# A change to a kernel

A Trainium2 kernel in raw Bass. Each change is traced through the code before it is run; then its result is given, and at the end why.

## The inputs

The reference program's inputs, by name, type and shape:

~~~text
x: float32 [2, 2048, 512]
cond_2048: float32 [2, 1024]
mask_BxSx1_fk1: float32 [2, 2048, 1]
L0_cond_ln_w: float32 [512]
L0_cond_ln_b: float32 [512]
L0_cond_Wq: float32 [512, 512]
L0_cond_bq: float32 [512]
L0_cond_Wk: float32 [512, 512]
L0_cond_bk: float32 [512]
L0_cond_Wv: float32 [512, 512]
L0_cond_bv: float32 [512]
L0_cond_W_emb: float32 [1024, 1024]
L0_cond_b_emb: float32 [1024]
L0_cond_ln2_w: float32 [512]
L0_cond_ln2_b: float32 [512]
L0_cond_W_out: float32 [512, 512]
L0_cond_b_out: float32 [512]
~~~

## The kernel

This version passes the check below. Parts that the changes do not touch are left out, as marked.

~~~python
from contextlib import ExitStack
import concourse.bass as bass
from concourse import mybir
F32 = mybir.dt.float32
F32R = mybir.dt.float32r
U32 = mybir.dt.uint32
I32 = mybir.dt.int32
ALU = mybir.AluOpType
ACT = mybir.ActivationFunctionType
AX_X = mybir.AxisListType.X
P = 128
EPS = 1e-5
# ... lines 13 to 15 left out
STAT_STEPS = 20
def cond_linear_attention(nc, x, cond, mask, ln_w, ln_b, wq, bq, wk, bk, wv, bv, w_emb, b_emb,
                          ln2_w, ln2_b, w_out, b_out, out):
    B, S, D = x.shape
    TE = cond.shape[1]
    DH = 64
    NB = D // P
    C = 4 * P
    NT = C // P
    NC = S // C
    NTE = TE // P
    H = D // DH
    YW = P + 2
    YS = 2 * P
# ... lines 30 to 33 left out
    LNW, LNB, BK, LN2W, LN2B, BEMB = 0, NB, 2 * NB, 3 * NB, 4 * NB, 5 * NB
    COND = BEMB + 2 * NB
    ROWS = COND + B * NTE
    FIRST = BK
    with ExitStack() as ctx:
        def sb(name, shape, dt=F32):
            return ctx.enter_context(nc.sbuf_tensor(name, shape, dt))
        def sem(name):
            return ctx.enter_context(nc.semaphore(name))
        ps = ctx.enter_context(nc.psum_tensor("ps", [P, 8, 512], F32))
        A, BB = 0, 4
        wk_hi, wk_lo = sb("wk_hi", [P, NB, D], F32R), sb("wk_lo", [P, NB, D], F32R)
        wq_hi, wq_lo = sb("wq_hi", [P, NB, D], F32R), sb("wq_lo", [P, NB, D], F32R)
        wo_hi, wo_lo = sb("wo_hi", [P, NB, D], F32R), sb("wo_lo", [P, NB, D], F32R)
# ... lines 48 to 54 stand in the diff
        semb_t = sb("semb_t", [P, B * NTE])
        emb_cols = sb("emb_cols", [P, B, 2 * NB])
        ab = sb("ab", [P, B, 2, NB])
        x_in = sb("x_in", [P, NT, D])
        z = sb("z", [P, NT, D])
        z_hi, z_lo = sb("z_hi", [P, NT, D], F32R), sb("z_lo", [P, NT, D], F32R)
        zT_hi, zT_lo = sb("zT_hi", [P, NB, C], F32R), sb("zT_lo", [P, NB, C], F32R)
        mrow, pen = sb("mrow", [P, C]), sb("pen", [P, C])
        pen_bias = sb("pen_bias", [P, 2, C])
# ... lines 64 to 67 left out
        qs = sb("qs", [P, 2, D])
        qmax = sb("qmax", [P, 2, H])
        eq = sb("eq", [P, NC * NT, D])
        g_acc = sb("g_acc", [P, NB, D])
        att = sb("att", [P, NB, YW])
        kmax, kmax_new, nmax, dmax, alpha = (sb(n, [P, NB]) for n in ("kmax", "kmax_new", "nmax", "dmax", "alpha"))
        zs, zs_new = sb("zs", [P, 2, NB]), sb("zs_new", [P, 2, NB])
        rz = sb("rz", [P, NB])
        def stat_tiles(n):
            return {"raw": sb(n + "_raw", [P, NT, 6]), "mv": sb(n + "_mv", [P, NT, 2]),
                    "v": sb(n + "_v", [P, NT]), "bits": sb(n + "_bits", [P, NT], U32),
                    "y": sb(n + "_y", [P, NT], I32), "a": sb(n + "_a", [P, NT]),
                    "b": sb(n + "_b", [P, NT]), "r": sb(n + "_r", [P, NT]),
                    "shift": sb(n + "_shift", [P, NT])}
        xst, yst = stat_tiles("xst"), [stat_tiles("yst0"), stat_tiles("yst1")]
        go = sb("go", [P, 1])
        res = sb("res", [P, NT, D])
        rec = sb("rec", [P, 2, H])
        gT = res[:]
        def eqT(g):
            return g_acc[:] if g == NC + 1 else z[:]
        y = [ekTm[:], x_in[:], ekTm[:], ekTm[:]]
        hT = [(ek_hi[:], ek_lo[:]), (z_hi[:], z_lo[:])]
        u = [kT[:, 0, :], kT[:, 1, :], qs[:, 0, :], qs[:, 1, :]]
        th = [ekT[:, 0, :], ekT[:, 1, :], pen_bias[:, 0, :], pen_bias[:, 1, :]]
        wemb = [kT[:, 0, :], kT[:, 1, :], ekT[:, 0, :], ekT[:, 1, :], pen_bias[:, 0, :], pen_bias[:, 1, :]] + \
            [x_in[:, t, :] for t in range(NT)]
# ... lines 95 to 105 stand in the diff
            ek_ps ek_hi_ok ek_lo_ok g_ps g_ok q_ps q_sum q_max q_shift q_exp reset_ok
            rz_ok gT_ps gT_ok att_ps att_step
            eqT_ps eqT_ok y_ps y_rec y_ok ystat y_norm yn_ok ynT_ps u_ok th_ok h_ok h_hi_ok h_lo_ok
            o_ps o_ok res_b""".split()
# ... lines 110 to 113 left out
        def blk(t, n):
            return t[:, n * P:(n + 1) * P]
        block = ctx.enter_context(nc.Block())
        @block.sync
        def _(sp):
            def load_x(i):
                sp.dma_start(x_in[:], x_tok[:, bass.ts(i, NT), :]).then_inc(s["x_ok"], 16)
            def load_mask(i):
                sp.dma_start(mrow[:], mask_row[0:1, bass.ts(i, C)].broadcast_to([P, C])).then_inc(s["mask_ok"], 16)
            def load_res(g, t):
                sp.dma_start(res[:, t, :], x_tok[:, NT * g + t, :]).then_inc(res_in[t], 16)
# ... lines 125 to 128 left out
            def next_x(i):
                sp.wait_ge(s["z_ok"], NT * i + NT)
# ... lines 131 to 134 left out
            for v, at in ((ln_w, LNW), (ln_b, LNB)):
                sp.dma_start(ln_rows[at:at + NB, :], v.rearrange("(c p) -> c p", p=P)).then_inc(s["ln_in"], 16)
            for v, at in ((bk, BK), (ln2_w, LN2W), (ln2_b, LN2B), (b_emb, BEMB)):
                n = v.shape[0] // P
                sp.dma_start(vec_rows[at - FIRST:at - FIRST + n, :], v.rearrange("(c p) -> c p", p=P)).then_inc(s["vec_in"], 16)
            sp.dma_start(vec_rows[COND - FIRST:, :], cond.rearrange("b (t p) -> (b t) p", p=P)).then_inc(s["vec_in"], 16)
            load_mask(0)
            for v, to in ((bq, bq_all), (bv, bv_all), (b_out, bo_all)):
                sp.dma_start(to[:], v.rearrange("(o d) -> o d", o=1).broadcast_to([P, D])).then_inc(s["bias_in"], 16)
            sp.dma_start(wo_raw, w_out.rearrange("(c p) n -> p c n", p=P)).then_inc(s["wo_in"], 16)
            for b in range(B):
# ... lines 146 to 152 left out
                if b == 0:
                    sp.wait_ge(s["k_masked"], NB * NC)
                    sp.wait_ge(s["z_ok"], NT * NC)
# ... lines 156 to 162 left out
                for g in range(i0, i0 + NC):
                    for t in range(NT):
                        sp.wait_ge(s["o_ok"], NT * g + t + 1)
                        sp.dma_start(out_tok[:, NT * g + t, :], res[:, t, :]).then_inc(stored[t], 16)
# ... lines 167 to 178 left out
            for t in range(NT):
                sp.wait_ge(stored[t], 16 * B * NC)
        @block.scalar
        def _(act):
            def copy(o, i, done, scale=1.0):
                act.activation(o, i, ACT.Copy, scale=scale).then_inc(s[done], 1)
            def ln_weight(f):
                return cols[:, LNW + f:LNW + f + 1]
            act.dma_start(x_in[:], x_tok[:, 0:NT, :]).then_inc(s["x_ok"], 16)
            for w, raw, done in ((wk, wk_raw, "wk_in"), (wq, wq_raw, "wq_in"), (wv, wv_raw, "wv_in")):
                act.dma_start(raw, w.rearrange("(c p) n -> p c n", p=P)).then_inc(s[done], 16)
            def normalise_x(i, z_read=False):
                act.wait_ge(s["x_norm"], i + 1)
                if z_read:
                    act.wait_ge(s["z_hi_ok"], NT * i)
                for t in range(NT):
                    if z_read:
                        act.wait_ge(s["z_lo_ok"], NT * (i - 1) + t + 1)
                    act.activation(z[:, t, :], x_in[:, t, :], ACT.Identity, bias=xst["shift"][:, t:t + 1],
                                   scale=xst["r"][:, t:t + 1]).then_inc(s["z_ok"], 1)
# ... lines 199 to 206 left out
            def k_phase(i):
                def pen_with_bias(j):
                    if j < 2:
                        act.wait_ge(s["pen_ok"], i + 1)
                    else:
                        act.wait_ge(s["k_max"], NB * i + j - 1)
                    act.activation(pen_bias[:, j % 2, :], pen[:], ACT.Identity,
                                   bias=cols[:, BK + j:BK + j + 1]).then_inc(s["penb_ok"], 1)
                def exp_k(j):
                    act.wait_ge(s["k_nmax"], NB * i + j + 1)
                    if j >= 2:
                        act.wait_ge(s["k_masked"], NB * i + j - 1)
                    act.activation(ekT[:, j % 2, :], kT[:, j % 2, :], ACT.Exp, bias=nmax[:, j:j + 1],
                                   accum_out=zs_new[:, 0, j:j + 1]).then_inc(s["k_exp"], 1)
                pen_with_bias(0)
                pen_with_bias(1)
                exp_k(0)
                pen_with_bias(2)
                exp_k(1)
                pen_with_bias(3)
                exp_k(2)
                exp_k(3)
            def exp_q(i, c, t):
                act.wait_ge(s["q_shift"], NT * i + t + 1)
                to = eq[:, c * NT + t, :] if isinstance(c, int) else \
                    eq[:, bass.ds(c * NT + t, 1), :].rearrange("p o d -> p (o d)")
                act.activation(to, qs[:, t % 2, :], ACT.Exp).then_inc(s["q_exp"], 1)
# ... lines 234 to 237 left out
            def phase1(i, c, first, last):
                if first:
                    z_high(i)
                    k_phase(i)
                    normalise_x(i + 1, z_read=True)
                else:
                    k_phase(i)
                    act.wait_ge(s["g_ps"], NB * i)
                    z_high(i)
                act.wait_ge(s["k_shift"], i + 1)
                act.activation(alpha[:], dmax[:], ACT.Exp).then_inc(s["k_alpha"], 1)
                exp_q(i, c, 0)
                if last:
                    ek_high(i)
                    exp_q(i, c, 1)
                else:
                    if not first:
                        normalise_x(i + 1, z_read=True)
                    exp_q(i, c, 1)
                    exp_q(i, c, 2)
                    zT_high(i + 1, BB)
                    exp_q(i, c, 3)
                    ek_high(i)
            def turn_q(g):
                for j in range(NB):
                    act.wait_ge(s["eqT_ps"], NB * g + j + 1)
                    copy(eqT(g)[:, j, :], ps[:, BB + j, :], "eqT_ok")
            def normalise_y(g):
                act.wait_ge(s["y_norm"], g + 1)
                for t in range(NT):
                    y_t = y[g % NC][:, t, :]
                    act.activation(y_t, y_t, ACT.Identity, bias=yst[g % 2]["shift"][:, t:t + 1],
                                   scale=yst[g % 2]["r"][:, t:t + 1]).then_inc(s["yn_ok"], 1)
            def scale_shift(b, g):
                act.wait_ge(s["ab_step"], 3 * B)
                for f in range(NB):
                    act.wait_ge(s["ynT_ps"], NB * g + f + 1)
                    act.activation(u[f], ps[:, BB + f, :], ACT.Identity, bias=ab[:, b, 1, f:f + 1],
                                   scale=ab[:, b, 0, f:f + 1]).then_inc(s["u_ok"], 1)
                for f in range(NB):
                    act.wait_ge(s["u_ok"], NB * g + f + 1)
# ... lines 279 to 281 left out
            def h_high(g):
                for f in range(NB):
                    act.wait_ge(s["h_ok"], NB * g + f + 1)
                    copy(hT[g % 2][0][:, f, :], th[f], "h_hi_ok")
            act.wait_ge(s["cols_ok"], 1)
            act.wait_ge(s["wk_in"], 16)
            for f in range(NB):
# ... lines 289 to 297 stand in the diff
                phase1(i0, 0, True, False)
                if b == 0:
                    act.activation(semb_t[:], cols[:, COND:ROWS], ACT.Tanh, scale=0.5).then_inc(s["sig_ok"], 1)
# ... lines 301 to 307 stand in the diff
                    phase1(i0 + c, c, False, False)
                phase1(i0 + NC - 1, NC - 1, False, True)
                act.wait_ge(s["z_hi_ok"], NT * (i0 + NC))
                act.wait_ge(s["z_lo_ok"], NT * (i0 + NC))
                turn_q(i0)
                act.wait_ge(s["wo_lo_ok"], NB)
# ... lines 314 to 316 left out
                for f in range(NB):
                    act.wait_ge(s["gT_ps"], NB * b + f + 1)
                    copy(gT[:, f, :], ps[:, BB + f, :], "gT_ok")
                exp_q(i0 + NC - 1, NC - 1, 2)
                exp_q(i0 + NC - 1, NC - 1, 3)
                if b == 0:
                    act.wait_ge(s["y_ps"], NT * (i0 + 1))
                turn_q(i0 + 1)
                normalise_y(i0)
                act.wait_ge(s["y_ps"], NT * (i0 + 2))
# ... lines 327 to 343 stand in the diff
        @block.gpsimd
        def _(pool):
            pool.memset(ident[:], 0.0).then_inc(s["ident0"], 1)
# ... lines 347 to 354 stand in the diff
                        pool.tensor_tensor(z_lo[:, t, :], z[:, t, :], z_hi[:, t, :].bitcast(F32),
                                           ALU.subtract).then_inc(s["z_lo_ok"], 1)
                with pool.Fori(b * (NC // 2), b * (NC // 2) + NC // 2) as pair:
                    for k in range(2):
                        g = 2 * pair + k
                        for f in range(NB):
                            pool.wait_ge(s["h_hi_ok"], NB * g + f + 1)
                            pool.tensor_tensor(hT[k][1][:, f, :], th[f], hT[k][0][:, f, :].bitcast(F32),
                                               ALU.subtract).then_inc(s["h_lo_ok"], 1)
                        for t in range(NT):
                            pool.wait_ge(res_in[t], 16 * g + 16)
                            pool.tensor_tensor(res[:, t, :], res[:, t, :], bo_all[:], ALU.add).then_inc(s["res_b"], 1)
        @block.vector
        def _(dve):
            def carry():
                dve.memset(go[:], 0.0)
            def tile_stats(src, st, t, step):
                dve.bn_stats(st["raw"][:, t, :], src[:, t, :]).then_inc(s[step], 1)
            def finish_stats(st, step, base, done, between=lambda k: None):
                n = NT
                def link(ins):
                    nonlocal n
                    n += 1
                    ins.then_inc(s[step], 1)
                def here():
                    between(n - 2 * NT)
                    dve.wait_ge(s[step], base + n)
                dve.wait_ge(s[step], base + NT)
                carry()
                for t in range(NT):
                    link(dve.bn_aggr(st["mv"][:, t, :], st["raw"][:, t, :]))
                here()
                link(dve.tensor_scalar(st["v"][:], st["mv"][:, :, 1], EPS, None, ALU.add))
                here()
                link(dve.tensor_scalar(st["bits"][:], st["v"][:].bitcast(U32), 1, None, ALU.logical_shift_right))
                here()
                link(dve.tensor_scalar(st["y"][:], st["bits"][:], -1.0, float(RSQRT_SEED), ALU.mult, ALU.add))
                root = st["y"][:].bitcast(F32)
                for k in range(3):
                    here()
                    link(dve.scalar_tensor_tensor(out=st["a"][:], in0=root, scalar=-0.5, in1=root, op0=ALU.mult, op1=ALU.mult))
                    here()
                    link(dve.tensor_tensor(st["b"][:], st["a"][:], st["v"][:], ALU.mult))
                    here()
                    link(dve.scalar_tensor_tensor(out=st["r"][:], in0=st["b"][:], scalar=1.5, in1=root, op0=ALU.add, op1=ALU.mult))
                    root = st["r"][:]
                here()
                dve.scalar_tensor_tensor(out=st["shift"][:], in0=st["mv"][:, :, 0], scalar=-1.0, in1=root,
                                         op0=ALU.mult, op1=ALU.mult).then_inc(s[done], 1)
                assert n == STAT_STEPS, n
            def x_stats(i):
                dve.wait_ge(s["x_ok"], 16 * i + 16)
                for t in range(NT):
                    tile_stats(x_in, xst, t, "xstat")
                finish_stats(xst, "xstat", STAT_STEPS * i, "x_norm")
            def penalty(i):
                dve.wait_ge(s["mask_ok"], 16 * i + 16)
                if not isinstance(i, int) or i:
                    dve.wait_ge(s["penb_ok"], NB * i)
                dve.tensor_scalar(pen[:], mrow[:], 1.0, MASK_PENALTY, ALU.subtract, ALU.mult).then_inc(s["pen_ok"], 1)
            def zT_low(i, bank):
                for f in range(NB):
# ... lines 417 to 423 stand in the diff
                                             op0=ALU.mult, op1=ALU.mult,
                                             accum_out=zs_new[:, 1, j:j + 1]).then_inc(s["k_masked"], 1)
                for j in range(NB):
                    n = NB * i + j + 1
                    dve.wait_ge(s["penb_ok"], n)
                    if j >= 2:
                        dve.wait_ge(s["k_exp"], NB * i + j - 1)
                    dve.wait_ge(s["k_ps"], n)
                    carry()
                    dve.tensor_tensor_reduce(kT[:, j % 2, :], ps[:, BB + j, :], pen_bias[:, j % 2, :], 1.0,
                                             kmax[:, j:j + 1], ALU.add, ALU.max,
                                             kmax_new[:, j:j + 1]).then_inc(s["k_max"], 1)
                    if j:
# ... lines 437 to 442 stand in the diff
                    dve.wait_ge(s["k_alpha"], i + 1)
                    dve.wait_ge(s["g_ps"], NB * i + j + 1)
                    dve.scalar_tensor_tensor(out=g_acc[:, j, :], in0=g_acc[:, j, :], scalar=alpha[:, j:j + 1],
                                             in1=ps[:, A + j, :], op0=ALU.mult, op1=ALU.add).then_inc(s["g_ok"], 1)
            def q_tile(i, t, bank):
# ... lines 448 to 451 left out
                dve.tensor_tensor(qs[:, t % 2, :], ps[:, bank, :], bq_all[:], ALU.add).then_inc(s["q_sum"], 1)
                q_heads = qs[:, t % 2, :].rearrange("p (h d) -> p h d", h=H)
# ... lines 454 to 456 left out
                dve.tensor_tensor(q_heads, q_heads, qmax[:, t % 2, :].unsqueeze(2).broadcast_to([P, H, DH]),
                                  ALU.subtract).then_inc(s["q_shift"], 1)
            def ek_low(i):
                for t in range(NT):
# ... lines 461 to 468 stand in the diff
                dve.tensor_tensor(dmax[:], kmax[:], kmax_new[:], ALU.subtract).then_inc(s["k_shift"], 1)
                dve.wait_ge(s["k_shift"], i + 1)
                dve.tensor_copy(kmax[:], kmax_new[:]).then_inc(s["k_saved"], 1)
                dve.wait_ge(s["k_alpha"], i + 1)
                dve.wait_ge(s["k_masked"], NB * i + NB)
                dve.tensor_tensor(zs[:], zs[:], alpha[:].unsqueeze(1).broadcast_to([P, 2, NB]), ALU.mult).then_inc(s["zs_step"], 1)
                dve.wait_ge(s["zs_step"], 2 * i + 1)
                dve.tensor_tensor(zs[:], zs[:], zs_new[:], ALU.add).then_inc(s["zs_step"], 1)
                q_tile(i, 0, BB)
                q_tile(i, 1, BB + 1)
                if left:
                    q_tile(i, 2, BB + 2)
                    q_tile(i, 3, BB + 3)
                    zT_low(i + 1, BB)
                ek_low(i)
                if left:
                    penalty(i + 1)
                if left > 1 and not first:
                    x_stats(i + 2)
            def reset(b):
# ... lines 489 to 498 stand in the diff
                for b in range(B):
                    dve.tensor_tensor(emb_cols[:, b, :], ps[:, BB + 3, 0:2 * B * NB].rearrange("p (c b) -> p b c", b=B)[:, b, :],
                                      cols[:, BEMB:BEMB + 2 * NB], ALU.add).then_inc(s["embc_ok"], 1)
                dve.wait_ge(s["embc_ok"], B)
                for b in range(B):
                    for k, w in ((0, LN2W), (1, LN2B)):
                        dve.scalar_tensor_tensor(out=ab[:, b, k, :], in0=emb_cols[:, b, 0:NB], scalar=1.0,
                                                 in1=cols[:, w:w + NB], op0=ALU.add, op1=ALU.mult).then_inc(s["ab_step"], 1)
                    dve.wait_ge(s["ab_step"], 3 * b + 2)
                    dve.tensor_tensor(ab[:, b, 1, :], ab[:, b, 1, :], emb_cols[:, b, NB:2 * NB],
                                      ALU.add).then_inc(s["ab_step"], 1)
            def att_blocks(b):
                dve.wait_ge(s["zs_step"], 2 * NC * (b + 1))
                dve.reciprocal(rz[:], zs[:, 0, :]).then_inc(s["rz_ok"], 1)
# ... lines 513 to 516 left out
                for h, r in enumerate(rows):
                    dve.tensor_tensor(part[h], of_head(bv_all, h), zs[r, 1, :].unsqueeze(2).broadcast_to([DH, NB, DH]),
                                      ALU.mult).then_inc(s["att_step"], 1)
# ... lines 520 to 522 left out
                for h in range(2):
                    dve.tensor_tensor(part[h], part[h], of_head(ps[:, A + 1, :], h), ALU.add).then_inc(s["att_step"], 1)
                dve.wait_ge(s["att_step"], 6 * b + 4)
                for h, r in enumerate(rows):
                    dve.tensor_tensor(att[r, :, DH * h:DH * h + DH], part[h],
                                      rz[r, :].unsqueeze(2).broadcast_to([DH, NB, DH]), ALU.mult).then_inc(s["att_step"], 1)
            def y_tile(g, t):
# ... lines 530 to 532 left out
                dve.wait_ge(s["y_ps"], n)
# ... lines 534 to 537 left out
                dve.tensor_tensor(y[g % NC][:, t, :].rearrange("p (q h d) -> p q h d", q=NB, h=2),
                                  tile[:, :, 0:P].rearrange("p q (h d) -> p q h d", h=2),
                                  rec_t.unsqueeze(3).broadcast_to([P, NB, 2, DH]), ALU.mult).then_inc(s["y_ok"], 1)
# ... lines 541 to 553 left out
            def silu_block(g, f):
                dve.wait_ge(s["th_ok"], NB * g + f + 1)
                dve.scalar_tensor_tensor(out=th[f], in0=th[f], scalar=1.0, in1=u[f],
                                         op0=ALU.add, op1=ALU.mult).then_inc(s["h_ok"], 1)
            def out_tile(g, t):
# ... lines 559 to 565 stand in the diff
            dve.memset(att[DH:P, :, P + 1:P + 2], 1.0).then_inc(s["att0"], 1)
            dve.wait_ge(s["vec_ps"], 1)
            dve.tensor_copy(cols[:, 0:FIRST], ps[:, 0, 0:FIRST]).then_inc(s["cols_ok"], 1)
# ... lines 569 to 604 stand in the diff
                        dve.wait_ge(s["wo_hi_ok"], f + 1)
# ... lines 606 to 622 stand in the diff
                    dve.tensor_copy(emb_rows[:, 0:D], ps[0:B, A, :]).then_inc(s["emb_ok"], 1)
                q_tile(i0 + NC - 1, 3, A + 3)
                att_blocks(b)
                y_with_stats(i0)
                y_finish(i0)
# ... lines 628 to 636 stand in the diff
                for t in range(NT):
                    silu_block(i0, t)
                for t in range(NT):
                    y_tile_stats(i0 + 2, t)
                y_finish(i0 + 2, every(3, lambda t: silu_block(i0 + 1, t)))
                for t in range(NT):
                    out_tile(i0, t)
                y_with_stats(i0 + 3)
                y_finish(i0 + 3, every(3, lambda t: silu_block(i0 + 2, t)))
                for t in range(NT):
                    out_tile(i0 + 1, t)
                if b + 1 < B:
                    x_stats(i0 + NC)
                for t in range(NT):
                    silu_block(i0 + 3, t)
                for t in range(NT):
                    out_tile(i0 + 2, t)
                if b + 1 < B:
# ... lines 655 to 663 stand in the diff
                pe.matmul(o, a[0], bb[0], start=start, stop=False)
                pe.matmul(o, a[0], bb[1], start=False, stop=False)
                return pe.matmul(o, a[1], bb[0], start=False, stop=stop)
# ... lines 667 to 676 stand in the diff
                for j in range(NB):
                    free(j)
                    for f in range(NB):
                        if j == 0:
                            pe.wait_ge(s["zT_lo_ok"], NB * i + f + 1)
                        last = split_product(ps[:, BB + j, :], (blk(wk_hi[:, f, :], j), blk(wk_lo[:, f, :], j)),
                                             (zT_hi[:, f, :], zT_lo[:, f, :]), f == 0, f == NB - 1)
                    last.then_inc(s["k_ps"], 1)
            def products_q(i, t, bank):
                for f in range(NB):
                    last = split_product(ps[:, bank, :], (blk(zT_hi[:, f, :], t), blk(zT_lo[:, f, :], t)),
                                         (wq_hi[:, f, :], wq_lo[:, f, :]), f == 0, f == NB - 1)
                last.then_inc(s["q_ps"], 1)
# ... lines 690 to 693 left out
            def turn_k(i):
                pe.wait_ge(s["k_masked"], NB * i + NB)
                for t in range(NT):
                    for j in range(NB):
                        last = turn(blk(ps[:, A + t, :], j), blk(ekTm[:, j, :], t))
                    last.then_inc(s["ek_ps"], 1)
            def products_g(i):
                for t in range(NT):
                    pe.wait_ge(s["z_lo_ok"], NT * i + t + 1)
                    for j in range(NB):
                        if t == 0:
                            pe.wait_ge(s["ek_lo_ok"], NT * i + j + 1)
                        last = split_product(ps[:, A + j, :], (blk(ek_hi[:, t, :], j), blk(ek_lo[:, t, :], j)),
                                             (z_hi[:, t, :], z_lo[:, t, :]), t == 0, t == NT - 1)
                        if t == NT - 1:
                            last.then_inc(s["g_ps"], 1)
            def turn_q(g, free):
                pe.wait_ge(s["q_exp"], NT * g + NT)
                for j in range(NB):
                    free(j)
# ... lines 714 to 722 stand in the diff
                        bank, at = A + 2 * (t % 2) + q // 2, (q % 2) * YS
# ... lines 724 to 733 stand in the diff
                for t in range(NT):
                    free(t)
                    for f in range(NB):
                        if t == 0:
                            pe.wait_ge(s["h_lo_ok"], NB * g + f + 1)
                        hi, lo = hT[g % 2]
                        last = split_product(ps[:, BB + t, :], (blk(hi[:, f, :], t), blk(lo[:, f, :], t)),
                                             (wo_hi[:, f, :], wo_lo[:, f, :]), f == 0, f == NB - 1)
                    last.then_inc(s["o_ps"], 1)
            def condition(h, bank):
                for t in range(NTE):
                    n = NTE * h + t
                    pe.wait_ge(wemb_in[n], 16)
                    last = pe.matmul(ps[0:B, bank, :], semb[:, t, :], wemb[n % NW], start=(t == 0), stop=(t == NTE - 1))
                last.then_inc(s["emb_ps"], 1)
            def ready(name, n):
# ... lines 750 to 775 stand in the diff
                products_k(i0, ready("o_ok", NT * (i0 - 1) + 1) if b else lambda j: None)
                if b == 0:
                    pe.wait_ge(s["wq_lo_ok"], NB)
# ... lines 779 to 785 stand in the diff
                    products_k(i, lambda j: None)
                    products_g(i - 1)
                    products_all_q(i)
                    pe.wait_ge(s["g_ok"], NB * i)
                    turn_z(i + 1, BB, ready("q_sum", NT * i + 1))
# ... lines 791 to 794 left out
                for t in range(2):
                    pe.wait_ge(s["k_max"], NB * i + t + 1)
                    products_q(i, t, BB + t)
                pe.wait_ge(s["g_ok"], NB * i)
                turn_k(i)
                pe.wait_ge(s["k_max"], NB * i + NB)
                turn_q(i0, lambda j: pe.wait_ge(s["q_sum"], NT * i + j + 1) if j < 2 else None)
                products_g(i)
# ... lines 803 to 808 stand in the diff
                    for j in range(NB):
                        last = turn(blk(ps[:, BB + f, :], j), blk(g_acc[:, j, :], f))
                    last.then_inc(s["gT_ps"], 1)
                if b == 0:
                    pe.wait_ge(s["semb_ok"], 1)
                    condition(0, A)
                    pe.wait_ge(s["wv_ok"], NB)
                products_q(i, 3, A + 3)
                pe.wait_ge(s["gT_ok"], NB * b + NB)
                for q in range(NB):
                    for f in range(NB):
                        last = pe.matmul(blk(ps[:, A + 1, :], q), blk(gT[:, f, :], q), blk(wv_sc[:, f, :], q),
                                         start=(f == 0), stop=(f == NB - 1))
                last.then_inc(s["att_ps"], 1)
# ... lines 823 to 828 stand in the diff
                if b == 0:
# ... lines 830 to 849 stand in the diff
                products_out(i0 + 2, ready("u_ok", NB * (i0 + 3) + 1))
                if b + 1 < B:
                    turn_z(i0 + NC, A, lambda f: None)
                products_out(i0 + NC - 1, ready("o_ok", NT * (i0 + NC - 2) + 1))
# ... lines 854 to 871 left out
~~~

## The check

Each version is built for the chip and then run in the instruction-level simulator with its race detector on. The run must end, and the outputs must be finite and agree with the reference within bounds. A version can fail by a data race, a semaphore race, a deadlock, NaN or inf, wrong values, a read of memory that it has not written, or a refusal by the build. The simulator fills memory that was never written with NaN and refuses most reads of bytes that still belong to an earlier tile.

## Change 1, to the kernel above

~~~diff
--- before.py
+++ after.py
@@ -48,7 +48,7 @@
         wv_sc = sb("wv_sc", [P, NB, D])
         bq_all, bv_all, bo_all = (sb(n, [P, D]) for n in ("bq_all", "bv_all", "bo_all"))
         ident = sb("ident", [P, P])
-        ln_rows = sb("ln_rows", [FIRST, P])
+        ones = sb("ones", [P, P])
         vec_rows = sb("vec_rows", [ROWS - FIRST, P])
         cols = sb("cols", [P, ROWS])
         semb = sb("semb", [P, NTE, B])
@@ -95,11 +95,11 @@
         NW = len(wemb)
         emb_rows = g_acc[0:B, 0:2, :].rearrange("b k d -> b (k d)")
         wk_raw, wq_raw, wv_raw, wo_raw = g_acc[:], ekTm[:], wv_sc[:], res[:]
-        bk_rows = qs[:, 0, :]
-        ones = eq[:, 0, 0:P]
+        ln_rows = eq[0:FIRST, 0, 0:P]
         lnb_wide = qs[:, 1, :].rearrange("p (c d) -> p c d", c=NB)
+        lnb_wk, lnb_wv = qs[:, 0, :], res[:, 0, :]
         names = """ln_in vec_in wk_in wq_in wv_in wo_in bias_in ident0 ident_ok ones_ok vec_ps cols_ok
-            lnb_ok bias_ps bk_row_ok bk_ps bk_ok bq_ok wk_hi_ok wq_hi_ok wv_ok wo_hi_ok wk_lo_ok wq_lo_ok wo_lo_ok
+            lnb_ok lnb_wk_step lnb_wv_step bias_ps bk_ok bq_ok bv_ok wq_sc_ok g_zero wk_hi_ok wq_hi_ok wv_ok wo_hi_ok wk_lo_ok wq_lo_ok wo_lo_ok
             sig_ok semb_step semb_ok emb_ps emb_ok embT_ps embc_ok ab_step att0
             x_ok mask_ok pen_ok penb_ok xstat x_norm z_ok zT_ps zT_hi_ok zT_lo_ok z_hi_ok z_lo_ok
             k_ps k_max k_nmax k_exp k_masked k_shift k_saved k_alpha zs_step
@@ -289,9 +289,12 @@
                 copy(wk_hi[:, f, :], wk_raw[:, f, :], "wk_hi_ok", ln_weight(f))
             normalise_x(0)
             zT_high(0, BB)
-            act.wait_ge(s["wq_in"], 16)
+            act.wait_ge(s["bias_ps"], 2)
             for f in range(NB):
-                copy(wq_hi[:, f, :], wq_raw[:, f, :], "wq_hi_ok", ln_weight(f))
+                copy(wq_raw[:, f, :], wq_raw[:, f, :], "wq_sc_ok", ln_weight(f))
+            for f in range(NB):
+                act.wait_ge(s["wq_sc_ok"], f + 1)
+                copy(wq_hi[:, f, :], wq_raw[:, f, :], "wq_hi_ok")
             act.wait_ge(s["bk_ok"], 1)
             for b in range(B):
                 i0 = b * NC
@@ -301,7 +304,7 @@
                     act.wait_ge(s["wo_in"], 16)
                     for f in range(NB):
                         copy(wo_hi[:, f, :], wo_raw[:, f, :], "wo_hi_ok", 0.5)
-                    act.wait_ge(s["bias_ps"], 3)
+                    act.wait_ge(s["lnb_wv_step"], NB)
                     for f in range(NB):
                         copy(wv_sc[:, f, :], wv_raw[:, f, :], "wv_ok", ln_weight(f))
                 with act.Fori(1, NC - 1) as c:
@@ -327,17 +330,19 @@
                 turn_q(i0 + 2)
                 scale_shift(b, i0)
                 normalise_y(i0 + 1)
-                act.wait_ge(s["y_ps"], NT * (i0 + 3))
-                turn_q(i0 + 3)
                 h_high(i0)
                 for g in range(i0 + 1, i0 + NC):
                     scale_shift(b, g)
                     if g + 1 < i0 + NC:
+                        h_high(g)
                         normalise_y(g + 1)
-                    elif b + 1 < B:
-                        act.wait_ge(s["y_ps"], NT * (i0 + NC))
-                        normalise_x(i0 + NC)
-                    h_high(g)
+                        if g == i0 + 1:
+                            turn_q(i0 + 3)
+                    else:
+                        if b + 1 < B:
+                            act.wait_ge(s["y_ps"], NT * (i0 + NC))
+                            normalise_x(i0 + NC)
+                        h_high(g)
                 if b + 1 < B:
                     zT_high(i0 + NC, A)
                     act.wait_ge(s["o_ps"], NT * (i0 + NC))
@@ -347,8 +352,19 @@
             pool.wait_ge(s["ident0"], 1)
             pool.affine_select(out=ident[:], in_=ident[:], compare_op=ALU.not_equal, fill=1.0, base=0,
                                pattern=[[-1, P]], channel_multiplier=1).then_inc(s["ident_ok"], 1)
+            for f in range(NB):
+                pool.wait_ge(s["wq_hi_ok"], f + 1)
+                pool.tensor_tensor(wq_lo[:, f, :], wq_raw[:, f, :], wq_hi[:, f, :].bitcast(F32),
+                                   ALU.subtract).then_inc(s["wq_lo_ok"], 1)
             pool.wait_ge(s["bias_in"], 48)
             for b in range(B):
+                if b == 0:
+                    pool.wait_ge(s["lnb_wk_step"], NB)
+                    pool.wait_ge(s["wk_lo_ok"], NB)
+                else:
+                    pool.wait_ge(s["gT_ps"], NB * b)
+                    pool.wait_ge(s["embT_ps"], 1)
+                pool.memset(g_acc[:], 0.0).then_inc(s["g_zero"], 1)
                 with pool.Fori(b * NC, b * NC + NC) as i:
                     for t in range(NT):
                         pool.wait_ge(s["z_hi_ok"], NT * i + t + 1)
@@ -417,7 +433,7 @@
                     dve.wait_ge(s["zT_hi_ok"], NB * i + f + 1)
                     dve.tensor_tensor(zT_lo[:, f, :], ps[:, bank + f, :], zT_hi[:, f, :].bitcast(F32),
                                       ALU.subtract).then_inc(s["zT_lo_ok"], 1)
-            def k_phase(i):
+            def k_phase(i, between=lambda j: None):
                 def masked(j):
                     dve.wait_ge(s["k_exp"], NB * i + j + 1)
                     dve.scalar_tensor_tensor(out=ekTm[:, j, :], in0=ekT[:, j % 2, :], scalar=1.0, in1=mrow[:],
@@ -437,6 +453,7 @@
                         masked(j - 1)
                     dve.wait_ge(s["k_max"], n)
                     dve.tensor_scalar(nmax[:, j:j + 1], kmax_new[:, j:j + 1], -1.0, None, ALU.mult).then_inc(s["k_nmax"], 1)
+                    between(j)
                 masked(NB - 1)
             def g_phase(i):
                 for j in range(NB):
@@ -461,8 +478,7 @@
                     dve.wait_ge(s["ek_hi_ok"], NT * i + t + 1)
                     dve.tensor_tensor(ek_lo[:, t, :], ps[:, A + t, :], ek_hi[:, t, :].bitcast(F32),
                                       ALU.subtract).then_inc(s["ek_lo_ok"], 1)
-            def phase1(i, first, left):
-                k_phase(i)
+            def after_k(i, first, left):
                 if not first:
                     g_phase(i - 1)
                 dve.wait_ge(s["k_max"], NB * i + NB)
@@ -489,10 +505,8 @@
                 if b:
                     dve.wait_ge(s["k_saved"], NC * b)
                     dve.wait_ge(s["att_step"], 6 * b)
-                    dve.wait_ge(s["embT_ps"], 1)
                 dve.memset(kmax[:], -LEAST)
-                dve.memset(zs[:], 0.0)
-                dve.memset(g_acc[:], 0.0).then_inc(s["reset_ok"], 1)
+                dve.memset(zs[:], 0.0).then_inc(s["reset_ok"], 1)
                 dve.wait_ge(s["reset_ok"], b + 1)
             def condition_scale():
                 dve.wait_ge(s["embT_ps"], 1)
@@ -559,7 +573,7 @@
                 dve.wait_ge(s["o_ps"], NT * g + t + 1)
                 dve.wait_ge(s["res_b"], NT * g + t + 1)
                 dve.tensor_tensor(res[:, t, :], ps[:, BB + t, :], res[:, t, :], ALU.add).then_inc(s["o_ok"], 1)
-            dve.memset(ones, 1.0).then_inc(s["ones_ok"], 1)
+            dve.memset(ones[:], 1.0).then_inc(s["ones_ok"], 1)
             dve.memset(att[:], 0.0).then_inc(s["att0"], 1)
             dve.wait_ge(s["att0"], 1)
             dve.memset(att[0:DH, :, P:P + 1], 1.0).then_inc(s["att0"], 1)
@@ -569,36 +583,46 @@
             dve.wait_ge(s["cols_ok"], 1)
             dve.wait_ge(s["ones_ok"], 1)
             for f in range(NB):
-                dve.tensor_scalar(lnb_wide[:, f, :], ones, cols[:, LNB + f:LNB + f + 1], None,
+                dve.tensor_scalar(lnb_wide[:, f, :], ones[:], cols[:, LNB + f:LNB + f + 1], None,
                                   ALU.mult).then_inc(s["lnb_ok"], 1)
             x_stats(0)
-            def low_weights(raw, hi, lo, got, ok):
-                for f in range(NB):
-                    dve.wait_ge(s[got], f + 1)
-                    dve.scalar_tensor_tensor(out=lo[:, f, :], in0=raw[:, f, :], scalar=cols[:, LNW + f:LNW + f + 1],
-                                             in1=hi[:, f, :].bitcast(F32), op0=ALU.mult, op1=ALU.subtract).then_inc(s[ok], 1)
-            dve.wait_ge(s["bias_ps"], 1)
-            dve.tensor_copy(bk_rows, ps[:, 1, :]).then_inc(s["bk_row_ok"], 1)
-            low_weights(wk_raw, wk_hi, wk_lo, "wk_hi_ok", "wk_lo_ok")
+            def weighted_by_lnb(to, raw, step):
+                dve.tensor_scalar(to, raw[:, 0, :], cols[:, LNB:LNB + 1], None, ALU.mult).then_inc(s[step], 1)
+                for f in range(1, NB):
+                    dve.wait_ge(s[step], f)
+                    dve.scalar_tensor_tensor(out=to, in0=raw[:, f, :], scalar=cols[:, LNB + f:LNB + f + 1], in1=to,
+                                             op0=ALU.mult, op1=ALU.add).then_inc(s[step], 1)
+            dve.wait_ge(s["wk_in"], 16)
+            weighted_by_lnb(lnb_wk, wk_raw, "lnb_wk_step")
+            for f in range(NB):
+                dve.wait_ge(s["wk_hi_ok"], f + 1)
+                dve.scalar_tensor_tensor(out=wk_lo[:, f, :], in0=wk_raw[:, f, :], scalar=cols[:, LNW + f:LNW + f + 1],
+                                         in1=wk_hi[:, f, :].bitcast(F32), op0=ALU.mult,
+                                         op1=ALU.subtract).then_inc(s["wk_lo_ok"], 1)
             dve.wait_ge(s["vec_ps"], 2)
             dve.tensor_copy(cols[:, FIRST:ROWS], ps[:, 0, 0:ROWS - FIRST]).then_inc(s["cols_ok"], 1)
             dve.wait_ge(s["cols_ok"], 2)
-            dve.wait_ge(s["bk_ps"], 1)
+            dve.wait_ge(s["bias_ps"], 2)
             dve.tensor_tensor(cols[:, BK:BK + NB], cols[:, BK:BK + NB],
-                              ps[:, 3, :].rearrange("p (j c) -> p j c", j=NB)[:, :, 0], ALU.add).then_inc(s["bk_ok"], 1)
+                              ps[:, 1, 0:2 * NB].rearrange("p (j c) -> p j c", j=NB)[:, :, 0], ALU.add).then_inc(s["bk_ok"], 1)
             penalty(0)
             zT_low(0, BB)
-            low_weights(wq_raw, wq_hi, wq_lo, "wq_hi_ok", "wq_lo_ok")
+            reset(0)
             dve.wait_ge(s["bias_in"], 48)
-            dve.wait_ge(s["bias_ps"], 3)
             dve.tensor_tensor(bq_all[:], bq_all[:], ps[:, 2, :], ALU.add).then_inc(s["bq_ok"], 1)
-            dve.tensor_tensor(bv_all[:], bv_all[:], ps[:, 0, :], ALU.add).then_inc(s["bq_ok"], 1)
-            dve.wait_ge(s["bq_ok"], 2)
-            reset(0)
-            x_stats(1)
+            dve.wait_ge(s["bq_ok"], 1)
             for b in range(B):
                 i0 = b * NC
-                phase1(i0, True, 2)
+                if b == 0:
+                    dve.wait_ge(s["x_ok"], 32)
+                    def between(j):
+                        dve.wait_ge(s["wq_lo_ok"], j + 1)
+                        tile_stats(x_in, xst, j, "xstat")
+                    k_phase(i0, between)
+                    finish_stats(xst, "xstat", STAT_STEPS, "x_norm")
+                else:
+                    k_phase(i0)
+                after_k(i0, True, 2)
                 x_stats(i0 + 2)
                 if b == 0:
                     for f in range(NB):
@@ -606,17 +630,27 @@
                         dve.scalar_tensor_tensor(out=wo_lo[:, f, :], in0=wo_raw[:, f, :], scalar=0.5,
                                                  in1=wo_hi[:, f, :].bitcast(F32), op0=ALU.mult,
                                                  op1=ALU.subtract).then_inc(s["wo_lo_ok"], 1)
+                    dve.wait_ge(s["wo_lo_ok"], NB)
+                    dve.wait_ge(s["wv_in"], 16)
+                    weighted_by_lnb(lnb_wv, wv_raw, "lnb_wv_step")
                     dve.wait_ge(s["sig_ok"], 1)
                     dve.scalar_tensor_tensor(out=semb_t[:], in0=semb_t[:], scalar=1.0, in1=cols[:, COND:ROWS],
                                              op0=ALU.add, op1=ALU.mult).then_inc(s["semb_step"], 1)
                     dve.wait_ge(s["semb_step"], 1)
                     dve.tensor_scalar(semb[:], semb_t[:].rearrange("p (b t) -> p t b", b=B), 0.5, None,
                                       ALU.mult).then_inc(s["semb_ok"], 1)
+                dve.wait_ge(s["g_zero"], b + 1)
                 with dve.Fori(1, NC - 2) as c:
-                    phase1(i0 + c, False, 2)
-                phase1(i0 + NC - 2, False, 1)
-                phase1(i0 + NC - 1, False, 0)
+                    k_phase(i0 + c)
+                    after_k(i0 + c, False, 2)
+                for left in (1, 0):
+                    k_phase(i0 + NC - 1 - left)
+                    after_k(i0 + NC - 1 - left, False, left)
                 g_phase(i0 + NC - 1)
+                if b == 0:
+                    dve.wait_ge(s["bias_ps"], 3)
+                    dve.tensor_tensor(bv_all[:], bv_all[:], ps[:, A + 2, :], ALU.add).then_inc(s["bv_ok"], 1)
+                    dve.wait_ge(s["bv_ok"], 1)
                 q_tile(i0 + NC - 1, 2, BB + 3)
                 if b == 0:
                     dve.wait_ge(s["emb_ps"], 1)
@@ -628,9 +662,8 @@
                 if b == 0:
                     dve.wait_ge(s["emb_ps"], 2)
                     dve.tensor_copy(emb_rows[:, D:2 * D], ps[0:B, A, :]).then_inc(s["emb_ok"], 1)
+                    condition_scale()
                 y_with_stats(i0 + 1)
-                if b == 0:
-                    condition_scale()
                 y_finish(i0 + 1)
                 for t in range(NT):
                     y_tile(i0 + 2, t)
@@ -655,9 +688,12 @@
                     penalty(i0 + NC)
                     zT_low(i0 + NC, A)
                     reset(b + 1)
+                out_tile(i0 + 3, 0)
+                out_tile(i0 + 3, 1)
+                if b + 1 < B:
                     x_stats(i0 + NC + 1)
-                for t in range(NT):
-                    out_tile(i0 + 3, t)
+                out_tile(i0 + 3, 2)
+                out_tile(i0 + 3, 3)
         @block.tensor
         def _(pe):
             def split_product(o, a, bb, start, stop):
@@ -667,10 +703,11 @@
             def turn(o, i):
                 return pe.transpose(o, i, ident[0:i.shape[0], 0:i.shape[0]])
             def turn_z(i, bank, free):
-                pe.wait_ge(s["z_ok"], NT * i + NT)
                 for f in range(NB):
                     free(f)
                     for t in range(NT):
+                        if f == 0:
+                            pe.wait_ge(s["z_ok"], NT * i + t + 1)
                         last = turn(blk(ps[:, bank + f, :], t), blk(z[:, t, :], f))
                     last.then_inc(s["zT_ps"], 1)
             def products_k(i, free):
@@ -714,9 +751,9 @@
                     for t in range(NT):
                         last = turn(blk(ps[:, BB + j, :], t), blk(eq[:, (g % NC) * NT + t, :], j))
                     last.then_inc(s["eqT_ps"], 1)
-            def products_y(g):
+            def products_y(g, tiles=range(NT)):
                 pe.wait_ge(s["eqT_ok"], NB * g + NB)
-                for t in range(NT):
+                for t in tiles:
                     if NT * g + t > 1:
                         pe.wait_ge(s["y_ok"], NT * g + t - 1)
                     for q in range(NB):
@@ -724,10 +761,11 @@
                         last = pe.matmul(ps[:, bank, at:at + YW], blk(eqT(g)[:, q, :], t), att[:, q, :], start=True, stop=True)
                     last.then_inc(s["y_ps"], 1)
             def turn_y(g, free):
-                pe.wait_ge(s["yn_ok"], NT * g + NT)
                 for f in range(NB):
                     free(f)
                     for t in range(NT):
+                        if f == 0:
+                            pe.wait_ge(s["yn_ok"], NT * g + t + 1)
                         last = turn(blk(ps[:, BB + f, :], t), blk(y[g % NC][:, t, :], f))
                     last.then_inc(s["ynT_ps"], 1)
             def products_out(g, free):
@@ -750,26 +788,21 @@
                 return lambda k: pe.wait_ge(s[name], n + k)
             pe.wait_ge(s["ident_ok"], 1)
             pe.wait_ge(s["ln_in"], 2 * 16)
-            turn(ps[:, 0, 0:FIRST], ln_rows[:]).then_inc(s["vec_ps"], 1)
+            turn(ps[:, 0, 0:FIRST], ln_rows).then_inc(s["vec_ps"], 1)
             pe.wait_ge(s["lnb_ok"], NB)
-            for bank, raw, got in ((1, wk_raw, "wk_in"), (2, wq_raw, "wq_in")):
-                pe.wait_ge(s[got], 16)
-                for f in range(NB):
-                    last = pe.matmul(ps[:, bank, :], lnb_wide[:, f, :], raw[:, f, :], start=(f == 0), stop=(f == NB - 1))
-                last.then_inc(s["bias_ps"], 1)
-            pe.wait_ge(s["bk_row_ok"], 1)
+            pe.wait_ge(s["wq_in"], 16)
+            for f in range(NB):
+                last = pe.matmul(ps[:, 2, :], lnb_wide[:, f, :], wq_raw[:, f, :], start=(f == 0), stop=(f == NB - 1))
+            last.then_inc(s["bias_ps"], 1)
+            pe.wait_ge(s["ones_ok"], 1)
+            pe.wait_ge(s["lnb_wk_step"], NB)
             for j in range(NB):
-                last = turn(blk(ps[:, 3, :], j), blk(bk_rows, j))
-            last.then_inc(s["bk_ps"], 1)
-            turn_z(0, BB, lambda f: None)
+                last = pe.matmul(ps[:, 1, 2 * j:2 * j + 2], blk(lnb_wk, j), ones[:, 0:2], start=True, stop=True)
+            last.then_inc(s["bias_ps"], 1)
             pe.wait_ge(s["vec_in"], 5 * 16)
             pe.wait_ge(s["cols_ok"], 1)
             turn(ps[:, 0, 0:ROWS - FIRST], vec_rows[:]).then_inc(s["vec_ps"], 1)
-            pe.wait_ge(s["cols_ok"], 2)
-            pe.wait_ge(s["wv_in"], 16)
-            for f in range(NB):
-                last = pe.matmul(ps[:, 0, :], lnb_wide[:, f, :], wv_raw[:, f, :], start=(f == 0), stop=(f == NB - 1))
-            last.then_inc(s["bias_ps"], 1)
+            turn_z(0, BB, lambda f: None)
             pe.wait_ge(s["wk_lo_ok"], NB)
             for b in range(B):
                 i0 = b * NC
@@ -779,7 +812,7 @@
                 products_all_q(i0)
                 turn_z(i0 + 1, BB, ready("q_sum", NT * i0 + 1))
                 if b == 0:
-                    pe.wait_ge(s["bq_ok"], 2)
+                    pe.wait_ge(s["bq_ok"], 1)
                 turn_k(i0)
                 with pe.Fori(1, NC - 1) as c:
                     i = i0 + c
@@ -803,6 +836,9 @@
                 pe.wait_ge(s["eqT_ok"], NB * i0 + NB)
                 products_q(i, 2, BB + 3)
                 pe.wait_ge(s["g_ok"], NB * i + NB)
+                if b == 0:
+                    pe.wait_ge(s["lnb_wv_step"], NB)
+                    pe.matmul(ps[:, A + 2, :], ones[:], lnb_wv, start=True, stop=True).then_inc(s["bias_ps"], 1)
                 for f in range(NB):
                     if f == NB - 1:
                         pe.wait_ge(s["q_sum"], NT * i + 3)
@@ -823,6 +859,7 @@
                 turn_q(i0 + 1, lambda j: None)
                 if b == 0:
                     pe.wait_ge(s["emb_ok"], 1)
+                pe.wait_ge(s["bv_ok"], 1)
                 pe.wait_ge(s["q_sum"], NT * i + NT)
                 pe.wait_ge(s["att_step"], 6 * b + 6)
                 products_y(i0)
@@ -830,20 +867,18 @@
                     pe.wait_ge(s["y_ok"], NT - 1)
                     condition(1, A)
                     pe.wait_ge(s["emb_ok"], 2)
-                products_y(i0 + 1)
-                if b == 0:
                     for k in range(2 * NB):
                         last = turn(ps[:, BB + 3, B * k:B * k + B], blk(emb_rows, k))
                     last.then_inc(s["embT_ps"], 1)
-                    turn_q(i0 + 2, lambda j: pe.wait_ge(s["embc_ok"], B) if j == 3 else None)
-                else:
-                    turn_q(i0 + 2, lambda j: None)
+                products_y(i0 + 1, range(0, 2))
+                turn_q(i0 + 2, lambda j: pe.wait_ge(s["embc_ok"], B) if b == 0 and j == 3 else None)
+                products_y(i0 + 1, range(2, NT))
                 turn_y(i0, ready("eqT_ok", NB * (i0 + 2) + 1))
                 products_y(i0 + 2)
-                turn_q(i0 + 3, ready("u_ok", NB * i0 + 1))
-                turn_y(i0 + 1, ready("eqT_ok", NB * (i0 + 3) + 1))
+                turn_y(i0 + 1, ready("u_ok", NB * i0 + 1))
                 products_out(i0, ready("u_ok", NB * (i0 + 1) + 1))
-                turn_y(i0 + 2, ready("o_ok", NT * i0 + 1))
+                turn_q(i0 + 3, ready("o_ok", NT * i0 + 1))
+                turn_y(i0 + 2, ready("eqT_ok", NB * (i0 + 3) + 1))
                 products_y(i0 + 3)
                 products_out(i0 + 1, ready("u_ok", NB * (i0 + 2) + 1))
                 turn_y(i0 + 3, ready("o_ok", NT * (i0 + 1) + 1))
~~~

### Trace

1. Hunks in order.
 - Tiles: `ln_rows` becomes a view of `eq`; `ones` becomes its own [P,P] tile.
 - `lnb_wk` = `qs[:,0,:]`, `lnb_wv` = `res[:,0,:]`; semaphores renamed and added.
 - ACT start: `wq_raw` is scaled in place after `bias_ps` 2. The `wv_sc` copies wait for `lnb_wv_step`.
 - ACT tail: `turn_q(i0 + 3)` and `h_high` move; one `y_ps` wait goes.
 - Pool: makes `wq_lo` and zeroes `g_acc`.
 - DVE: `k_phase` gets `between`, `phase1` becomes `after_k`, `reset` loses the `g_acc` memset, `weighted_by_lnb` is new. The bv add moves to bank A+2, and `condition_scale` and `out_tile(i0 + 3, ...)` move.
 - PE: `turn_z` and `turn_y` wait per tile. Bias products go to banks 2 and 1, later A+2. The embedding transposes into BB+3 move ahead of `products_y(i0 + 1)`, which is split around `turn_q(i0 + 2)`. The tail is reordered.

2. Tiles. With D = C = 512, NB = NT = 4. `ones` takes 512 B per partition, as the old [8,128] tile did. `ln_rows` is written by the SP DMAs and read by the PE after `ln_in` 32. `eq[:, 0, :]` is next written by `exp_q(0, 0, 0)`, which waits for `q_shift`, far downstream of that transpose.

3. Bias for k. Is `lnb_wk` complete when read? DVE chains f = 1..3 with `dve.wait_ge(s[step], f)`, and the PE waits for `lnb_wk_step` NB. Four matmuls write bank 1 columns 0:8 in pairs, each with `start=True` on its own columns. DVE reads `ps[:, 1, 0:2 * NB]` as 4 × 2 after `bias_ps` 2. `lnb_wide` lies in `qs[:, 1, :]`, so the two halves are disjoint. Banks 0, 1 and 2 are next written by `turn_k(i0)`, behind `bq_ok` 1, which DVE gives after its reads of all three.

4. wq. ACT overwrites `wq_raw` after `bias_ps` 2, so the PE product has finished and `wq_in` was seen. `wq_hi` waits for `wq_sc_ok`; Pool subtracts after `wq_hi_ok`. `wq_raw` is `ekTm`: does `masked(j)` overwrite a block too early? Block 0 is written in trip 1, after `between(0)` waited for `wq_lo_ok` 1; block 1 in trip 2, after `between(1)`; block 3 after `between(3)`. Each write has its wait.

5. Statistics of tile 1. `x_stats(0)` leaves `xstat` at 20. Four `tile_stats` bring 24, which is `base + NT` in `finish_stats(xst, "xstat", STAT_STEPS, "x_norm")`. ACT's `normalise_x(1)` stands after its `k_phase(0)`, so DVE's `k_phase` can finish first, and `k_shift` follows `x_norm` 2 on DVE. No cycle there.

6. `g_acc`. For b = 0 Pool waits for `lnb_wk_step` NB and `wk_lo_ok` NB; the latter follows `wk_hi_ok`, so every reader of `wk_raw` is done. For b = 1 it waits for `gT_ps` 4 and `embT_ps` 1, the last readers. DVE waits for `g_zero` b + 1 before the first `g_phase`.

7. wv and bv. `lnb_wv` overwrites `wo_raw` block 0 only after `wo_lo_ok` NB, which implies the `wo_hi` copies. ACT overwrites `wv_raw` after `lnb_wv_step` NB. The PE writes A+2 after `g_ok` NB*i + NB; DVE reads it after `bias_ps` 3; the next PE use of A+2 is in `products_y(i0)`, behind `bv_ok` 1. `gT` overwrites `res` after `gT_ps`, behind the `lnb_wv` matmul on the PE, and the Trainium skill's TensorE page has matmuls completing in program order.

8. ACT tail. The wait `y_ps` NT*(i0+3) before `turn_q(i0 + 3)` is gone, and both use `z` for b = 0. Can ACT overwrite `z` while `products_y(2)` reads it? `normalise_y(2)` precedes it and waits for `y_norm` 3; DVE's tiles of g = 2 each waited for `y_ps`, up to 12. That order replaces the wait.

9. Moved embedding transposes, b = 0, i0 = 0. The PE stream is now: `turn_q(i0 + 1, lambda j: None)`, writing BB+0 to BB+3; `emb_ok` 1, `bv_ok`, `q_sum`, `att_step`; `products_y(0)`; `pe.wait_ge(s["y_ok"], NT - 1)`; `condition(1, A)`; `pe.wait_ge(s["emb_ok"], 2)`; then `turn(ps[:, BB + 3, B * k:B * k + B], blk(emb_rows, k))`. Only afterwards does `products_y(i0 + 1, range(0, 2))` run `pe.wait_ge(s["eqT_ok"], NB * g + NB)`, that is `eqT_ok` 8.

10. Who still reads BB+3 then? ACT's `turn_q(i0 + 1)` copies `ps[:, BB + 3, :]` as its fourth copy and gives `eqT_ok` 8. For b = 0 ACT first runs `act.wait_ge(s["y_ps"], NT * (i0 + 1))`, so these copies begin only after `products_y(0)` completes. Before the change the transposes stood behind `products_y(i0 + 1)` and its `eqT_ok` 8.

11. Does something else order copy 4 before the transposes? `y_ok` 3 comes from DVE, from `y_ps` alone as printed. `condition(1, A)` waits for `wemb_in`, DMA loads whose issue lines are left out. `emb_ok` 2 comes from DVE after `y_with_stats(0)`, `y_finish(0)` and `emb_ps` 2; it writes `emb_rows` and waits for no `eqT_ok` or `yn_ok` in the printed lines. The bodies of `y_with_stats` and `y_finish` are left out, but nothing printed makes g = 0 depend on ACT's second `turn_q`. `products_y(0)` itself needed only `eqT_ok` 4. So the fourth copy has no printed order against the PE's write.

12. Effect. In likely timing ACT finishes its four copies while DVE runs the y statistics, so values may come out right, yet nothing enforces it. The PSUM page of the Trainium skill also names a PE write and a ScalarE read of one bank and quadrant at once as a collision; the transposes write columns 0:2*B*NB on all 128 partitions, inside the region ACT reads.

13. Remaining places. `turn_q(i0 + 2)` between the halves of `products_y(1)` stands behind `eqT_ok` 8, and for j = 3 behind `embc_ok`. ACT waits for `y_ps` 8 before overwriting `z`, and the PE reaches tiles 2 and 3 without ACT's copies, so no deadlock. The tail: `turn_y(1)` on `u_ok` 1.., `products_out(0)` on `u_ok` 5.., `turn_q(3)` on `o_ok` 1.., `turn_y(2)` on `eqT_ok` 13..: each names the previous reader of BB. `out_tile(0)` on DVE comes before `y_with_stats(3)`, so `turn_q(3)` can be fed.

14. Weighing. The other removed waits are replaced by a chain. The moved embedding transposes lose the `eqT_ok` 8 that protected BB+3 for b = 0. The expectation is that the race detector reports the PE write to bank BB+3 against ACT's read of it; wrong values would need unusual timing, so the race ranks first. What remains uncertain is the unseen body of `y_finish` and the unseen loads.

Verdict before the run: it fails with a data race (chance of passing: 14 in 100).

### Result

The version failed with a data race.

~~~text
PsumBankConflict: PSUM bank conflict (core 0): PE WRITE(ps) and the earlier Activation READ(ps) both use PSUM bank 7, partitions 0-31, and nothing orders them: the earlier instruction is Activation instruction #153 and engine PE is only synchronized with Activation instructions through #147.
Prior Instruction I-578 : ACT Activation wait:S[eqT_ps]>=8 out=[dt.float32@z_set+1536:[[2048, 128], [1, 512]]] in=[dt.float32@ps_set+3584:[[4096, 128], [1, 512]], 0, 1, 0] func=ActivationFunctionType.Copy  update:S[eqT_ok]++1
Current Instruction I-4037 :  PE Matmult wait:S[emb_ok]>=2 out=[dt.float32@ps_set+3584:[[4096, 128], [1, 2]]] in=[dt.float32@ident_set:[[128, 2], [1, 2]], dt.float32@g_acc_set:[[2048, 2], [1, 128]]] start_tensor_calc=True stop_tensor_calc=True is_transpose=True tile_size=(32, 128) tile_position=(0, 0) 
~~~

## Trying a fix

Steps 9 to 11 of the trace found this fault. PE instruction I-4037, waiting only for `emb_ok` 2, is an embedding transpose into bank 7, which is BB+3; Activation I-578, carrying `eqT_ps` 8, is the fourth copy. A repair can supply `eqT_ok` 8 before the transposes.

~~~diff
--- before.py
+++ after.py
@@ -868,4 +868,5 @@
                     condition(1, A)
                     pe.wait_ge(s["emb_ok"], 2)
+                    pe.wait_ge(s["eqT_ok"], NB * (i0 + 2))
                     for k in range(2 * NB):
                         last = turn(ps[:, BB + 3, B * k:B * k + B], blk(emb_rows, k))
~~~

The PE now waits until the copy out of BB+3 has finished. That copy needs only `y_ps` 4 and `eqT_ps` 8, both given by earlier PE work, so no cycle arises. ACT's ninth `eqT_ok` follows a `y_ps` 8 wait, behind these transposes, so the count cannot run ahead. The moved order stays. The remaining risk is a second fault in the reordered tail or in batch 1 that this one hid. Chance of passing: 86 in 100.

The patched version passed the check.

The run confirms that this one wait is enough in the simulator; the patched version was not run on a chip. It cures the fault: the order is real and no wider than needed, since `products_y(i0 + 1)` asks for the same count next. All moved lines stay; only the overlap of the transposes with ACT's copies goes. The check asks for no other mending. The other hunks passed together, and none was tested alone.

## Why change 1 failed

The rule that decides is the checker's: accesses by two engines to one PSUM bank and partitions need an order between them. The Trainium skill's PSUM page makes it real on the chip, where a TensorE write and a ScalarE read that overlap on one bank and quadrant raise `PSUM_COLLISION` and the read mostly gets wrong data. This kernel was not run on a chip. Before the change, the first wait of `products_y(i0 + 1)` protected the transposes.

The trace in hindsight. The forecast was right, and steps 9 to 11 decided it. Step 11 rested partly on the left-out bodies of `y_with_stats` and `y_finish` and on the left-out loads behind `wemb_in`; the message's #147 against #153 settles that they give no such order. Step 8 leans on the left-out `n` in `y_tile`, and step 3 on the left-out `products_all_q`; the patched version, which differs by one wait on `eqT_ok`, supports both in the simulator. Step 12's "likely timing" is a guess that no run shows. The patched version showed no second fault, and the trace had named none.

To carry over. When PE writes to a shared PSUM bank are moved ahead of a call, list the waits inside that call, here `eqT_ok` 8 in `products_y(i0 + 1)`, and check that the bank's last access by another engine is still ordered before them, directly or through other waits.
